# A change to a kernel

A Trainium2 kernel in raw Bass. Each change is traced through the code before it is run; then its result is given, and at the end why.

## The inputs

From the reference program:

~~~python
kernel_name = 'mk_xattn_ffn_d2_seqx_r4_e822e7'
~~~

The reference program's inputs, by name, type and shape:

~~~text
x: float32 [16, 512, 256]
ctx_1024: float32 [16, 64, 256]
mask_SxS2_bk0: bool [512, 64]
mask_BxS2_bk1: bool [16, 64]
L0_xattn_Wq: float32 [256, 256]
L0_xattn_bq: float32 [256]
L0_xattn_Wk: float32 [256, 256]
L0_xattn_bk: float32 [256]
L0_xattn_Wv: float32 [256, 256]
L0_xattn_bv: float32 [256]
L0_xattn_Wo: float32 [256, 256]
L0_xattn_bo: float32 [256]
L0_ffn_Wr: float32 [256, 8]
L0_ffn_br: float32 [8]
L0_ffn_W_up: float32 [4, 256, 682]
L0_ffn_b_up: float32 [4, 682]
L0_ffn_W_down: float32 [8, 682, 256]
L0_ffn_b_down: float32 [8, 256]
L1_xattn_wq: float32 [256, 256]
L1_xattn_bq: float32 [256]
L1_xattn_wk: float32 [256, 256]
L1_xattn_bk: float32 [256]
L1_xattn_wv: float32 [256, 256]
L1_xattn_bv: float32 [256]
L1_xattn_wo: float32 [256, 256]
L1_xattn_bo: float32 [256]
L1_ffn_Wg: float32 [8, 256, 256]
L1_ffn_Wu: float32 [8, 256, 256]
L1_ffn_Wd: float32 [8, 256, 256]
L1_ffn_Wr: float32 [256, 8]
L1_ffn_temperature: float32 [1]
~~~

## The kernel

This version passes the check below. Parts that the changes do not touch are left out, as marked.

~~~python
import math
from contextlib import ExitStack
import numpy as np
import concourse.bass as bass
from concourse import mybir
F32 = mybir.dt.float32
F32R = mybir.dt.float32r
BF16 = mybir.dt.bfloat16
F16 = mybir.dt.float16
I32 = mybir.dt.int32
U8 = mybir.dt.uint8
ALU = mybir.AluOpType
# ... lines 13 to 15 left out
B, S, D = 16, 512, 256
SK = 64
H, DH = 16, 16
KC = D // P
TT = S // P
HH = H // KC
NP = H // 2
NT = B * TT
# ... lines 24 to 58 left out
def layernorm_means(dve, xs, parts, stats, mv, sem, start, passed, before, mv_free):
# ... lines 60 to 67 left out
    dve.sem_inc(passed, 1)
# ... lines 69 to 71 left out
def layernorm_stats(dve, xs, parts, stats, mv, rstd, tmp, sem, start, passed, before=()):
# ... lines 73 to 80 left out
    dve.sem_inc(passed, 1)
# ... lines 82 to 87 left out
    var, guess, y = tmp[:, 0, cols], tmp[:, 1, cols], rstd[:, cols]
    dve.tensor_scalar(var, mv[:, cols, 1], LN_EPS, None, ALU.add).then_inc(sem, 1)
# ... lines 90 to 94 left out
    dve.tensor_scalar(y.bitcast(I32), guess.bitcast(I32), -1.0, RSQRT_MAGIC, ALU.mult, ALU.add).then_inc(sem, 1)
    n += 1
    for k in range(NEWTON):
        dve.wait_ge(sem, start + n)
        dve.scalar_tensor_tensor(guess, y, -0.5, y, ALU.mult, ALU.mult).then_inc(sem, 1)
        n += 1
        dve.wait_ge(sem, start + n)
        dve.tensor_tensor(guess, guess, var, ALU.mult).then_inc(sem, 1)
        n += 1
        dve.wait_ge(sem, start + n)
        dve.scalar_tensor_tensor(y, guess, 1.5, y, ALU.add, ALU.mult).then_inc(sem, 1)
# ... lines 106 to 114 left out
def constant_parts(sc, const):
# ... lines 116 to 125 left out
    def selectors(pool):
# ... lines 127 to 144 left out
        pool.tensor_tensor(half_sums[:, :], headmask[:, 0:HH // 2], headmask[:, HH // 2:HH], ALU.add).then_inc(made, 1)
        pool.wait_ge(made, 8 + PAIR_ROWS)
        pool.tensor_tensor(evenodd[:, :], half_sums[:, 0:2], half_sums[:, 2:4], ALU.add).then_inc(made, 1)
# ... lines 148 to 151 left out
def alloc_shared(nc, ctx):
# ... lines 153 to 160 left out
    shared["turned"] = sc.sb("turned", [P, 4, P], side="right")
# ... lines 162 to 164 left out
def setup_parts(sc, const, kv, w, psum, v_bank, V_BANKS, shared, layer):
# ... lines 166 to 171 left out
    turned, turned_out, turned_twice = sc.sem("ctx_turned"), sc.sem("ctx_turned_out"), sc.sem("ctx_turned_twice")
# ... lines 173 to 208 left out
    def turn_context(pe):
        pe.wait_ge(ctx_loaded, 16)
        for c in range(KC):
            for n in range(NC8):
                t = pe.transpose(psum[:, 2 * c + n // 4, (n % 4) * P:(n % 4 + 1) * P], ctx_in[:, n, c * P:(c + 1) * P],
                                 const["ident"][:, :])
                if n % 4 == 3:
                    t.then_inc(turned, 1)
# ... lines 217 to 236 left out
    def context_out(act):
        for n in range(2 * KC):
            act.wait_ge(turned, n + 1)
# ... lines 240 to 257 left out
    def keys_out(dve, i):
# ... lines 259 to 262 left out
        dve.scalar_tensor_tensor(kv["kT_lo"][:, m, cols], psum[:, 4 + i, :], kv["bk"][:, m:m + 1],
                                 kv["kT_hi"][:, m, cols].bitcast(F32), ALU.add, ALU.subtract).then_inc(k_out, 1)
# ... lines 265 to 274 left out
    def key_pads(dve):
        dve.tensor_scalar(kv["pad"][:, :], pad32[:, :].bitcast(U8), BIG, None, ALU.mult)
    def values_out(dve, b):
# ... lines 278 to 280 left out
        for a in range(2):
# ... lines 282 to 284 left out
            dve.tensor_tensor(kv["v"][rows, b, :, 0:DH], heads, bias, ALU.add).then_inc(v_out, 1)
# ... lines 286 to 289 left out
def router_scores(sc, const, logits, psum, shared, br, w_next):
    names = ("bias", "top", "total", "score", "by_e", "turned", "same_e", "cand")
    bias, top, total, score, by_e, turned, same_e, cand = (shared[n] for n in names)
# ... lines 293 to 323 left out
    def stages(dve):
# ... lines 325 to 332 left out
        def centre(part):
# ... lines 334 to 337 left out
            then(dve.tensor_tensor(x, logits[:, tiles, :], bias[:, :].unsqueeze(1).to_broadcast([P, t.shape[1], E]), ALU.add))
            then(dve.tensor_reduce(t, x, AX.X, ALU.max))
            dve.tensor_tensor(x, x, over_e(t), ALU.subtract).then_inc(centred, 1)
        def divide(part):
# ... lines 342 to 344 left out
            then(dve.tensor_reduce(t, x, AX.X, ALU.add))
            then(dve.reciprocal(t, t))
            then(dve.tensor_tensor(x, x, over_e(t), ALU.mult))
# ... lines 348 to 350 left out
        def turned_out():
            dve.sem_inc(all_by_e, 1)
            then(dve.memset(cand[:, :], 1 << TOP_BIT))
            dve.wait_ge(by_e_turned, 1)
            then(dve.tensor_copy(turned[:, :, :], psum[:, 0, :].rearrange("p (r q) -> p r q", r=4)))
        return centre, divide, by_expert, turned_out
    return dict(load_bias=load_bias, load_next=load_next, all_loaded=all_loaded, same_expert=same_expert, exp=exp, turn=turn, stages=stages)
def attention(nc, const, kv, psum, src, dst, dst_normed, dst_turned, logits_all, setup_of=None, scores_of=None, opening_of=None):
    masked = kv["masked"]
    ident = const["ident"]
    with ExitStack() as ctx:
        sc = Scope(nc, ctx, kv["name"], const)
        x_in = sc.sb("x_in", [P, 2, TT, D])
        x_bias = sc.sb("x_bias", [P, 2, TT, D])
        x_new = sc.sb("x_new", [P, 2, TT, D])
        normed = sc.sb("normed", [P, TT, D])
# ... lines 367 to 381 left out
        rstd, shift = sc.sb("rstd", [P, 2 * TT]), sc.sb("shift", [P, 2 * TT])
        tmp = sc.sb("ln_tmp", [P, 2, 2 * TT])
        minus_half = sc.sb("minus_half", [P, 2 * TT])
        mask_cur = sc.sb("mask_cur", [P, 2, S], BF16) if masked else None
# ... lines 386 to 388 left out
        shifted, rooted, halves_made = sc.sem("shifted"), sc.sem("rooted"), sc.sem("halves_made")
        norm_in, norm_out = sc.sem("norm_in"), sc.sem("norm_out")
# ... lines 391 to 394 left out
        turned, turned_hi, turned_lo = sc.sem("turned"), sc.sem("turned_hi"), sc.sem("turned_lo")
# ... lines 396 to 407 left out
        cleared, passed = sc.sem("cleared"), sc.sem("passed")
# ... lines 409 to 423 left out
        def there(b):
            return not isinstance(b, int) or 0 <= b < B
# ... lines 426 to 434 left out
        def _(sp):
            def load(b, p, half):
                after(sp, norm_in, done(TT, b - 1, 0))
                after(sp, bias_done, b - 1)
                sp.dma_start(x_in[:, p, :, :], src[bass.ds(b, 1), :, :].rearrange("o (t p) d -> p (o t) d", p=P)).then_inc(x_loaded[p], 16)
            def store_x(b, p, half):
                sp.wait_ge(x_ready, done(KC, b, KC))
                sp.dma_start(dst[bass.ds(b, 1), :, :].rearrange("o (t p) d -> p (o t) d", p=P), x_new[:, p, :, :]).then_inc(stored[p], 16)
            def store_normed(b, p, half):
                if dst_normed is None:
                    if isinstance(b, int) and b == B - 1:
                        sp.wait_ge(tile_out, TT)
                    else:
                        sp.wait_ge(new_out, b + 1)
                    sp.dma_start(dst_turned[bass.ds(b, 1), :, :, :].rearrange("o c p s -> p (o c) s"), newT[:, p, :, :]).then_inc(kept[p], 16)
                    return
                sp.wait_ge(norm_out, done(TT, b, TT))
                sp.dma_start(dst_normed[bass.ds(b, 1), :, :].rearrange("o (t p) d -> p (o t) d", p=P),
                             normed_new[:, p, :, :]).then_inc(kept[p], 16)
            def body(b, p, half):
                if opening and isinstance(b, int) and b == B - 3:
                    sp.wait_ge(kept[0], 16)
                    opening["load_first"](sp)
                if opening and isinstance(b, int) and b == B - 1:
                    opening["load_second"](sp)
                if there(b - 1):
                    store_x(b - 1, 1 - p, half + p - 1)
                if there(b + 3):
                    load(b + 3, 1 - p, half + 1 + p)
                if dst_turned is None and there(b - 1):
                    store_normed(b - 1, 1 - p, half + p - 1)
                if dst_turned is not None and there(b - 2):
                    store_normed(b - 2, p, half - 1)
            def close(n):
                if opening:
                    opening["load_third"](sp)
                if dst_turned is not None:
                    store_normed(n - 2, 0, B // 2 - 1)
                store_x(n - 1, 1, B // 2 - 1)
                store_normed(n - 1, 1, B // 2 - 1)
            if setup:
                setup["load"](sp, lambda: load(0, 0, 0), lambda: load(1, 1, 0))
            else:
                for b in range(2):
                    load(b, b, 0)
            load(2, 0, 1)
            if scored:
                scored["load_bias"](sp)
                scored["load_next"](sp, setup["v_out"], setup["split_lo"])
            batches(sp, body, close)
            if scored:
                scored["all_loaded"](sp)
            for p in range(2):
                sp.wait_ge(stored[p], 16 * (B // 2))
                sp.wait_ge(kept[p], 16 * (B // 2))
        @block.gpsimd
        def _(pool):
            if setup:
                setup["identity"](pool)
                setup["clear"](pool)
                setup["selectors"](pool)
            if scored:
                scored["same_expert"](pool)
            if opening:
                opening["expert_order"](pool)
            pool.memset(s_max[:, :, :, :], 0.0).then_inc(cleared, 1)
            pool.memset(minus_half[:, :], -0.5).then_inc(halves_made, 1)
            pool.wait_ge(halves_made, 1)
            def roots(b):
                ahead, new = there(b + 2), there(b - 1)
                pool.wait_ge(ln, ln_start(b) + mean_steps(ahead + new))
                if ahead:
                    after(pool, norm_in, done(TT, b + 2, 0))
                if new:
                    after(pool, norm_out, done(TT, b - 1, 0))
                pool.sem_inc(passed, 1)
                cols = slice(0 if ahead else TT, 2 * TT if new else TT)
                r, s = rstd[:, cols], shift[:, cols]
                pool.tensor_scalar(r, mv[:, cols, 1], LN_EPS, None, ALU.add).then_inc(rooted, 1)
                pool.wait_ge(rooted, b * 3 + 1)
                pool.tensor_tensor(r, r, minus_half[:, cols], ALU.pow).then_inc(rooted, 1)
# ... lines 516 to 521 stand in the diff
                at_start = isinstance(b, int) and b == 0
                after(pool, av_made, done(KC, b - 1, 0))
                if isinstance(b, int) and b == 1:
                    pool.wait_ge(shifted, 1)
                if at_start:
                    pool.wait_ge(norm_in, TT)
                    if setup:
                        pool.wait_ge(setup["made"], setup["made_all"])
                        pool.wait_ge(setup["k_out"], 2 * KC)
                pool.sem_inc(passed, 1)
                if not (at_start and setup):
                    own_values(b, p)
                after(pool, st_made, done(NP, b - 1, 0))
                own = const["evenodd"][:, :].unsqueeze(1).unsqueeze(3).to_broadcast([P, KC, 2, SK])
                for out, k in ((kb_hi, kv["kT_hi"]), (kb_lo, kv["kT_lo"])):
                    cols = k[:, :, bass.ds(b * SK, SK)].bitcast(F32).unsqueeze(2).to_broadcast([P, KC, 2, SK])
                    pool.tensor_tensor(out[:, p, :, :, :], cols, own, ALU.mult).then_inc(kb_ready, 1)
            def input_bias(b, p, half):
                at_start = isinstance(b, int) and b == 0
                pool.wait_ge(x_loaded[p], 16 * (half + 1))
                after(pool, x_ready, done(KC, b - 1, 0))
                bo = kv["bo"][:, :].unsqueeze(1).to_broadcast([P, TT, D])
                if at_start and setup:
                    pool.wait_ge(setup["small_loaded"], 5 * 16)
                pool.sem_inc(passed, 1)
                pool.tensor_tensor(x_bias[:, p, :, :], x_in[:, p, :, :], bo, ALU.add).then_inc(bias_done, 1)
            def body(b, p, half):
                if there(b + 1):
# ... lines 550 to 555 stand in the diff
            input_bias(0, 0, 0)
            if setup:
                pool.wait_ge(setup["v_out"], 2 * B)
                own_values(0, 0)
            batches(pool, body, roots)
        @block.tensor
        def _(pe):
            def turn_input(b, p):
                pe.wait_ge(norm_in, done(TT, b, TT))
                after(pe, lg_out, b - 3)
                for c in range(KC):
                    for t in range(TT):
                        m = pe.transpose(psum[:, c, t * P:(t + 1) * P], normed[:, t, c * P:(c + 1) * P], ident[:, :])
                m.then_inc(turned, 1)
            def queries(b, p):
                pe.wait_ge(turned_lo, b + 1)
                for m in range(KC):
                    for c in range(KC):
                        cols = slice(m * P, (m + 1) * P)
                        q = three_passes(pe, psum[:, m, :], kv["wq_hi"][:, c, cols], kv["wq_lo"][:, c, cols],
                                         nT_hi[:, c, :], nT_lo[:, c, :], c == 0, c == KC - 1)
                    q.then_inc(q_made, 1)
            def masks(p):
                for t in range(TT):
                    for j in range(PAIR_ROWS):
                        keys = slice(j % 2 * SK, (j % 2 + 1) * SK)
                        pe.matmul(psum[:, 2 + j, t * P:(t + 1) * P], mask_cur[keys, p, t * P:(t + 1) * P], const["keysel"][keys, :, :],
                                  start=t == 0, stop=False)
            def maxima(b, p, c):
                pe.wait_ge(q_hi, done(KC, b, c + 1))
                if c == 0:
                    pe.wait_ge(kb_ready, done(2, b, 2))
                    after(pe, max_ready, b)
                    after(pe, exp_done, done(NP, b - 1, NP))
                    if masked:
                        pe.wait_ge(mask_ready, b + 1)
                else:
                    pe.wait_ge(s_taken, done(2 * KC, b, 2 * c))
                if masked and not (c == 0 and isinstance(b, int) and b == 0):
                    masks(p)
                for t in range(TT):
                    for j in range(PAIR_ROWS):
                        rows = slice(j * ROWS, (j + 1) * ROWS)
                        m = pe.matmul(psum[:, 2 + j, t * P:(t + 1) * P], qT_hi[rows, p, c, t * P:(t + 1) * P],
                                      kb_hi[rows, p, c, :, :], start=not masked, stop=not masked or t == TT - 1)
                m.then_inc(s_made, 1)
            def turn_maxima(b):
                pe.wait_ge(s_taken, done(2 * KC, b, 2 * KC))
                after(pe, av_taken, done(KC, b - 1, 1))
                if there(b - 3):
                    pe.wait_ge(new_out, b - 2)
                for t in range(TT):
                    m = pe.transpose(psum[:, 1, t * P:(t + 1) * P], s_max[:, t, :, :].rearrange("p j r -> p (j r)"), ident[:, :])
                m.then_inc(max_turned, 1)
            def scores(b, p, c):
                if c == 0:
                    pe.wait_ge(q_lo, done(KC, b, KC))
                else:
                    pe.wait_ge(exp_done, done(NP, b, c * PAIR_ROWS))
                quarters = [(psum[:, 2 + j, :], slice(j * ROWS, (j + 1) * ROWS)) for j in range(PAIR_ROWS)]
                for out, rows in quarters:
                    pe.matmul(out, kb_hi[rows, p, c, :, :], qT_hi[rows, p, c, :], start=True, stop=False)
                for out, rows in quarters:
                    pe.matmul(out, kb_hi[rows, p, c, :, :], qT_lo[rows, p, c, :], start=False, stop=False)
                for out, rows in quarters:
                    pe.matmul(out, kb_lo[rows, p, c, :, :], qT_hi[rows, p, c, :], start=False, stop=False)
                if c == 0:
                    pe.wait_ge(max_ready, b + 1)
                for out, rows in quarters:
                    m = pe.matmul(out, const["negsel"][rows, c, :], maxT[rows, :], start=False, stop=not masked)
                    if not masked:
                        m.then_inc(st_made, 1)
                if masked:
                    for j, (out, rows) in enumerate(quarters):
                        keys = slice(j % 2 * SK, (j % 2 + 1) * SK)
                        pe.matmul(out, const["keysel"][keys, :, :], mask_cur[keys, p, :], start=False, stop=True).then_inc(st_made, 1)
            def weighted_values(b, p, r):
                pe.wait_ge(exp_done, done(NP, b, (r + 1) * PAIR_ROWS))
                if r == 0:
                    pe.wait_ge(v_ready, b + 1)
# ... lines 636 to 638 left out
                pe.sem_inc(av_begun, 1)
# ... lines 640 to 645 left out
            def turn_values(b, r):
                pe.wait_ge(av_copied, done(2 * KC, b, 2 * r + 2))
                if r == 0 and there(b + 1):
                    pe.wait_ge(q_lo, done(KC, b + 1, KC))
                elif r == 0:
# ... lines 651 to 680 left out
            def body(b, p, half):
                nxt = there(b + 1)
                scores(b, p, 0)
                if nxt:
                    turn_input(b + 1, 1 - p)
                if there(b - 1):
# ... lines 687 to 689 left out
                if nxt:
                    queries(b + 1, 1 - p)
                    maxima(b + 1, 1 - p, 0)
# ... lines 693 to 695 left out
                if nxt:
                    maxima(b + 1, 1 - p, 1)
                if there(b - 2):
# ... lines 699 to 701 left out
                if there(b - 2):
                    route(b - 2, p, 0)
                if nxt:
                    turn_maxima(b + 1)
                if there(b - 2):
# ... lines 707 to 741 left out
            def set_up_and_first():
# ... lines 743 to 754 left out
                maxima(0, 0, 0)
                for b in range(8, 12):
                    setup["values"](pe, b)
                maxima(0, 0, 1)
# ... lines 759 to 768 left out
            else:
# ... lines 770 to 773 left out
                masks(0)
                unread(pe, psum[:, 7, :], const["ident16"], 2)
                queries(0, 0)
                for c in range(KC):
                    maxima(0, 0, c)
                    if c == 0:
                        unread(pe, psum[:, 7, :], const["ident16"], 5)
                turn_maxima(0)
            batches(pe, body, close)
        @block.scalar
        def _(act):
            def input_hi(b, p):
                act.wait_ge(turned, b + 1)
                after(act, q_made, done(KC, b, 0))
                act.activation(nT_hi[:, :, :], psum[:, 0:KC, :], ACT.Copy).then_inc(turned_hi, 1)
            def queries_hi(b, p, m):
                act.wait_ge(q_made, done(KC, b, m + 1))
                act.activation(qT_hi[:, p, m, :], psum[:, m, :], ACT.Identity, bias=kv["bq"][:, m:m + 1]).then_inc(q_hi, 1)
            def exps(b, pairs):
                if 0 in pairs:
                    after(act, av_made, done(KC, b, 0))
                for j in pairs:
                    act.wait_ge(st_made, done(NP, b, j + 1))
                    act.activation(probs[:, j, :], psum[:, 2 + j % PAIR_ROWS, :], ACT.Exp, scale=DH ** -0.5).then_inc(exp_done, 1)
            def values_copy(b, r):
                act.wait_ge(av_made, done(KC, b, r + 1))
                after(act, a_turned, b)
                after(act, lg_turned, b - 2)
                for a in range(2):
                    act.activation(av_raw[:, r, a, :], psum[:, 6 + a, :], ACT.Copy).then_inc(av_copied, 1)
            def maxima_copy(b):
                act.wait_ge(max_turned, b + 1)
                after(act, st_made, done(NP, b, 0))
                act.activation(maxT[:, :], psum[:, 1, :], ACT.Copy).then_inc(max_ready, 1)
            def new_copy(b, p, half, bank):
                act.wait_ge(new_turned, b + 1)
                after(act, lg_made, b)
                if dst_turned is not None:
                    after(act, kept[p], half * 16)
                act.activation(newT[:, p, :, :], psum[:, bank:bank + KC, :], ACT.Copy).then_inc(new_out, 1)
            def input_norm(b, p):
                act.wait_ge(shifted, b)
                after(act, turned, b)
                for t in range(TT):
                    act.activation(normed[:, t, :], x_in[:, p, t, :], ACT.Identity, bias=shift[:, t:t + 1],
                                   scale=rstd[:, t:t + 1]).then_inc(norm_in, 1)
            def new_norm(b, p, half):
                act.wait_ge(shifted, b + 3)
                if dst_normed is not None:
                    after(act, kept[p], half * 16)
                after(act, new_turned, b - 1)
                for t in range(TT):
                    act.activation(normed_new[:, p, t, :], x_new[:, p, t, :], ACT.Identity, bias=shift[:, TT + t:TT + t + 1],
                                   scale=rstd[:, TT + t:TT + t + 1]).then_inc(norm_out, 1)
            def logits_rows(b, bank):
                act.wait_ge(lg_made, b + 1)
                after(act, lg_turned, b)
                act.activation(by_row[:, :], psum[:, bank, 0:P], ACT.Copy).then_inc(lg_copied, 1)
            def attention_hi(b):
                act.wait_ge(a_turned, b + 1)
                after(act, o_made, done(KC, b, 0))
                for c in range(KC):
                    act.activation(aT_hi[:, c, :], psum[:, 6 + c, :], ACT.Copy).then_inc(a_hi, 1)
            def body(b, p, half):
                ends = opening and not there(b + 1)
                if ends:
                    opening["high_parts"](act, range(0, 3))
                exps(b, range(0, 2))
                if there(b + 1):
                    input_hi(b + 1, 1 - p)
                exps(b, range(2, 4))
                if ends:
                    opening["rows_hi"](act)
                    opening["sigmoid_exp"](act)
                exps(b, range(4, 8))
                if there(b + 1):
                    queries_hi(b + 1, 1 - p, 0)
                values_copy(b, 0)
                if there(b + 1):
                    queries_hi(b + 1, 1 - p, 1)
# ... lines 854 to 861 stand in the diff
                    opening["distance_exps"](act)
                if there(b - 2):
                    new_copy(b - 2, p, half - 1, 0)
                attention_hi(b)
                if there(b - 2):
                    logits_rows(b - 2, 0)
                if there(b + 1):
                    maxima_copy(b + 1)
                if scored and not there(b + 1):
                    scored["exp"](act, 0)
            def close(n):
                new_copy(n - 2, 0, B // 2 - 1, 4)
                logits_rows(n - 2, 4)
                new_norm(n - 1, 1, B // 2 - 1)
                if scored:
                    scored["exp"](act, 1)
            if setup:
                setup["context_out"](act)
                setup["high_parts"](act)
            input_hi(0, 0)
            for m in range(KC):
                queries_hi(0, 0, m)
            input_norm(1, 1)
            maxima_copy(0)
            batches(act, body, close)
        @block.vector
        def _(dve):
            def mask_of(b, p):
                after(dve, st_made, done(NP, b - 1, 0))
                dve.tensor_scalar(mask_cur[:, p, :], kv["mask"][:, :], kv["pad"][:, bass.ds(b, 1)], -BIG,
                                  ALU.mult, ALU.add).then_inc(mask_ready, 1)
            def layernorms(b, p, half, ahead_of_new=None):
                ahead, new = there(b + 2), there(b - 1)
                def before_input():
                    dve.wait_ge(x_loaded[p], half * 16 + 32)
                def before_new():
                    ahead_of_new()
                    dve.wait_ge(x_ready, done(KC, b - 1, KC))
                kinds = [(x_in[:, p, :, :], 0, before_input)] * ahead + [(x_new[:, 1 - p, :, :], 1, before_new)] * new
                xs, parts, before = zip(*kinds)
                layernorm_means(dve, xs, parts, stats, mv, ln, ln_start(b), passed, before, lambda: dve.wait_ge(shifted, b + 1))
            def first_norm():
                for t in range(TT):
                    dve.tensor_scalar(normed[:, t, :], x_in[:, 0, t, :], mv[:, t, 0:1], rstd[:, t:t + 1],
                                      ALU.subtract, ALU.mult).then_inc(norm_in, 1)
            def second_stats():
                dve.wait_ge(norm_in, TT)
                layernorm_stats(dve, [x_in[:, 1, :, :]], [0], stats, mv, rstd, tmp, ln, ln_steps(1), passed, [lambda: dve.wait_ge(x_loaded[1], 16)])
                dve.wait_ge(ln, 2 * ln_steps(1))
                second_shift(0)
            def second_shift(col):
                cols = slice(col, col + TT)
                dve.scalar_tensor_tensor(shift[:, 0:TT], mv[:, cols, 0], -1.0, rstd[:, cols], ALU.mult, ALU.mult).then_inc(shifted, 1)
            def input_lo(b):
                dve.wait_ge(turned_hi, b + 1)
                dve.tensor_tensor(nT_lo[:, :, :], psum[:, 0:KC, :], nT_hi[:, :, :].bitcast(F32), ALU.subtract).then_inc(turned_lo, 1)
            def queries_lo(b, p, m):
                dve.wait_ge(q_hi, done(KC, b, m + 1))
                dve.scalar_tensor_tensor(qT_lo[:, p, m, :], psum[:, m, :], kv["bq"][:, m:m + 1],
                                         qT_hi[:, p, m, :].bitcast(F32), ALU.add, ALU.subtract).then_inc(q_lo, 1)
            def maxima(b, c, half):
                if half == 0:
                    if c == 0:
                        after(dve, max_turned, b)
                    dve.wait_ge(s_made, done(KC, b, c + 1))
                s = psum[:, 2:2 + PAIR_ROWS, half * 2 * P:(half + 1) * 2 * P].rearrange("p j (t a k) -> p t j a k", a=2, k=SK)
                dve.tensor_reduce(s_max[:, 2 * half:2 * half + 2, :, 2 * c:2 * c + 2], s, AX.X, ALU.max).then_inc(s_taken, 1)
            def normalise(b, r):
                if r == 0:
                    after(dve, a_turned, b)
                dve.wait_ge(av_turned, done(KC, b, r + 1))
                av = psum[:, 6 * r:6 * r + 2, :].rearrange("p k (n c) -> p (k n) c", c=SLOT)
                dve.reciprocal(recip[:, r, :], av[:, :, DH]).then_inc(av_recip, 1)
                dve.wait_ge(av_recip, done(KC, b, r + 1))
                dve.tensor_tensor(att[:, r, :, :].rearrange("p t (n c) -> p (t n) c", c=DH), av[:, :, 0:DH],
                                  recip[:, r, :].unsqueeze(2).to_broadcast([P, NT // 2, DH]), ALU.mult).then_inc(av_taken, 1)
            def router_copy(b, bank):
                dve.wait_ge(lg_turned, b + 1)
                rows = psum[:, bank, P:2 * P].rearrange("p (t e) -> p t e", e=SLOT)[:, :, 0:E]
                dve.tensor_copy(logits_all[:, bass.ds(b * TT, TT), :], rows).then_inc(lg_out, 1)
            def last_router_copy(b):
                dve.wait_ge(lg_made, b + 1)
                dve.tensor_copy(logits_all[:, bass.ds(b * TT, TT), :], psum[:, 6, 0:TT * SLOT].rearrange("p (t e) -> p t e", e=SLOT)[:, :, 0:8]).then_inc(lg_out, 1)
            def attention_lo(b):
                for c in range(KC):
                    dve.wait_ge(a_hi, done(KC, b, c + 1))
                    dve.tensor_tensor(aT_lo[:, c, :], psum[:, 6 + c, :], aT_hi[:, c, :].bitcast(F32), ALU.subtract).then_inc(a_lo, 1)
            def residual(b, p, half):
                dve.wait_ge(bias_done, b + 1)
                after(dve, stored[p], half * 16)
                after(dve, norm_out, done(TT, b, 0))
                for n in range(KC):
                    dve.wait_ge(o_made, done(KC, b, n + 1))
                    tiles = slice(2 * n, 2 * n + 2)
                    dve.tensor_tensor(x_new[:, p, tiles, :], psum[:, 6 + n, :].rearrange("p (t d) -> p t d", d=D),
                                      x_bias[:, p, tiles, :], ALU.add).then_inc(x_ready, 1)
            def body(b, p, half):
                nxt = there(b + 1)
                ends = opening and not nxt
                if ends:
                    divide()
                    opening["low_parts"](dve, range(0, 3))
                if masked and nxt:
                    mask_of(b + 1, 1 - p)
                def ahead_of_new():
                    if nxt:
                        input_lo(b + 1)
                    if there(b - 1):
                        residual(b - 1, 1 - p, half + p - 1)
                if there(b - 1):
                    layernorms(b, p, half, ahead_of_new)
# ... lines 973 to 983 stand in the diff
                        inhibit()
                        distances()
                        opening["rows_lo"](dve)
                        opening["low_parts"](dve, range(3, 4))
                    elif ends:
                        opening["low_parts"](dve, range(4, 6))
                        in_zone()
                if nxt:
                    for r in range(2):
                        maxima(b + 1, 1, r)
                elif scored:
                    centre(0)
                attention_lo(b)
                if there(b - 2):
                    router_copy(b - 2, 0)
                if scored and not nxt:
                    divide(0)
                if ends:
                    nearest()
            def last_copies(p):
                if dst_turned is not None:
                    dve.wait_ge(kept[p], 16 * (B // 2 - 1))
                for t in range(TT):
                    dve.wait_ge(tile_turned, t + 1)
                    rows = slice(t * P, (t + 1) * P)
                    dve.tensor_copy(newT[:, p, :, rows], psum[:, 4 + t % 2, 0:KC * P].rearrange("p (c s) -> p c s", c=KC)).then_inc(tile_out, 1)
            def close(n):
                layernorms(n, 0, B // 2, lambda: residual(n - 1, 1, B // 2 - 1))
                if scored:
                    by_expert(0)
                if opening:
                    second()
                router_copy(n - 2, 4)
                last_copies(1)
                last_router_copy(n - 1)
                if scored:
                    dve.wait_ge(lg_out, B)
                    centre(1)
                    divide(1)
                    by_expert(1)
                    turned_out()
            if scored:
                centre, divide, by_expert, turned_out = scored["stages"](dve)
            if opening:
                divide, inhibit, distances, in_zone, nearest, second = opening["stages"](dve)[:6]
            if masked:
                mask_of(0, 0)
            if setup:
                layernorm_stats(dve, [x_in[:, p, :, :] for p in range(2)], [0, 1], stats, mv, rstd, tmp, ln, 0, passed,
                                [lambda: dve.wait_ge(x_loaded[0], 16), lambda: dve.wait_ge(x_loaded[1], 16)])
                dve.wait_ge(ln, ln_steps(2))
            else:
                layernorm_stats(dve, [x_in[:, 0, :, :]], [0], stats, mv, rstd, tmp, ln, 0, passed, [lambda: dve.wait_ge(x_loaded[0], 16)])
                dve.wait_ge(ln, ln_steps(1))
            first_norm()
            if setup:
                setup["context_twice"](dve)
                for i in range(2 * KC):
                    setup["keys_out"](dve, i)
                setup["query_rest"](dve)
                setup["output_rest"](dve)
            input_lo(0)
            if setup:
                for b in range(0, 4):
                    setup["values_out"](dve, b)
            if setup:
                dve.tensor_copy(rstd[:, 0:TT], rstd[:, TT:2 * TT])
                second_shift(TT)
            else:
                second_stats()
            for m in range(KC):
                queries_lo(0, 0, m)
            dve.wait_ge(cleared, 1)
            for c in range(KC):
                if setup:
                    for b in range(4 + 4 * c, 8 + 4 * c):
                        setup["values_out"](dve, b)
                for half in range(2):
                    maxima(0, c, half)
            if setup:
# ... lines 1064 to 1066 left out
def alloc_layer(sc, masked):
    kv = {"masked": masked, "name": sc.phase}
# ... lines 1069 to 1076 left out
    if masked:
# ... lines 1078 to 1083 left out
PER_LANE = TOPK // P
# ... lines 1085 to 1114 left out
def route_expert_choice(nc, const, psum, shared, rows_dram, idx, signs, setup_of, past):
    with ExitStack() as ctx:
        sc = Scope(nc, ctx, "choice", const)
        score, by_e, turned, same_e, cand = (shared[n] for n in ("score", "by_e", "turned", "same_e", "cand"))
# ... lines 1119 to 1122 left out
        before, minus_ones = sc.sb("before", [P, P], BF16), sc.sb("minus_ones", [P, P], BF16)
# ... lines 1124 to 1135 left out
        passed = sc.sb("passed", [P, E, PER_LANE, NT], F16)
# ... lines 1137 to 1202 left out
        def _(pe):
            for i in range(TOP_BIT + 1):
# ... lines 1205 to 1208 left out
                elif i < SETUP_ITEMS:
# ... lines 1210 to 1232 left out
        def _(dve):
# ... lines 1234 to 1241 left out
            for i in range(TOP_BIT + 1):
                dve.tensor_scalar(hits[:, :], turned[:, :, :].rearrange("p r q -> p (r q)"), cand[:, :].bitcast(F32), 0.0,
                                  ALU.is_ge, ALU.add, accum_out=count[:, :]).then_inc(hit, 1)
# ... lines 1245 to 1247 left out
                elif 0 <= item < SETUP_ITEMS:
                    setup["values_out"](dve, item - 2 * KC)
                elif item == SETUP_ITEMS:
                    setup["query_rest"](dve)
                elif item == SETUP_ITEMS + 1:
                    setup["output_rest"](dve)
                elif item == SETUP_ITEMS + 2:
                    setup["key_masks"](dve)
                elif item == SETUP_ITEMS + 3:
# ... lines 1257 to 1259 left out
                dve.tensor_scalar(drop[:, :], psum[:, 1, 0:1], float(TOPK), float(tried), ALU.is_lt, ALU.mult).then_inc(decided, 1)
# ... lines 1261 to 1270 left out
            with nc.allow_low_precision(reason="a count of at most 64 is exact in 16 bits"):
                dve.tensor_reduce(above_count[:, :], above[:, :, :], AX.X, ALU.add).then_inc(flagged, 1)
            dve.wait_ge(made, CONSTANTS)
            dve.wait_ge(ties_ranked, 1)
            then(dve.tensor_tensor_scan(tie_run[:, :, :].rearrange("p e t -> p (e t)"), keep_on[:, :, :].rearrange("p e t -> p (e t)"),
                                        psum[:, 5, :], 0.0, ALU.mult, ALU.add))
            then(dve.scalar_tensor_tensor(chosen[:, :, :], by_expert_and_tile(6), TIED - 1.0 - TOPK, tie_run[:, :, :], ALU.add, ALU.is_lt))
            dve.tensor_tensor_scan(row_run[:, :, :].rearrange("p e t -> p (e t)"), keep_on[:, :, :].rearrange("p e t -> p (e t)"),
                                   chosen[:, :, :].rearrange("p e t -> p (e t)"), 0.0, ALU.mult, ALU.add).then_inc(row_run_made, 1)
# ... lines 1280 to 1283 left out
            for g in range(2):
                own = slice(g * HALF_E, (g + 1) * HALF_E)
                dve.wait_ge(row_copied, (g + 1) * HALF_E)
                dve.tensor_tensor(passed[:, own, :, :], row_of[:, own, :, :], own_rank[:, :, :].unsqueeze(1).to_broadcast([P, HALF_E, PER_LANE, NT]),
# ... lines 1288 to 1290 left out
            then(dve.tensor_tensor(passed_half[:, :, :, :], passed[:, :, :, 0:NT // 2], passed[:, :, :, NT // 2:], ALU.add))
            then(dve.tensor_tensor(passed_quarter[:, :, :, :], passed_half[:, :, :, 0:NT // 4], passed_half[:, :, :, NT // 4:], ALU.add))
            then(dve.tensor_reduce(tile_of[:, :, :], passed_quarter[:, :, :, :], AX.X, ALU.add))
            then(dve.scalar_tensor_tensor(idx[:, :, :], tile_of[:, :, :], float(P), row_of[:, :, :, NT - 1], ALU.mult, ALU.add))
# ... lines 1295 to 1302 left out
def expert_choice_mixture(nc, const, psum, idx, signs, x, x_normed, w_up, b_up, w_down):
    with ExitStack() as ctx:
# ... lines 1305 to 1323 left out
        turned, xT_hi_made, xT_ready = sc.sem("turned"), sc.sem("xT_hi_made"), sc.sem("xT_ready")
# ... lines 1325 to 1328 left out
        cleared, passed, bu_copied = sc.sem("cleared"), sc.sem("passed"), sc.sem("bu_copied")
# ... lines 1330 to 1349 left out
        def _(pool):
            def pass_wait():
                pool.sem_inc(passed, 1)
            def gather(e, i, h):
# ... lines 1354 to 1360 left out
                after(pool, turned, e * 2 + h - 3)
# ... lines 1362 to 1366 left out
            def add(e, i, h):
# ... lines 1368 to 1373 left out
                for t in range(HT):
# ... lines 1375 to 1377 left out
                    pool.indirect_dma_start(x, at, y[:, h, t, :], None, compute_op=ALU.add).then_inc(added[h], 16)
            def body(q, last):
                e = q * EP
                for i in range(EP):
                    for h in range(2):
                        if not last:
                            gather(e + EP + i, i, h)
                        add(e + i, i, h)
# ... lines 1386 to 1392 left out
        def _(pe):
            def turn(g, j, q):
# ... lines 1395 to 1399 left out
                m.then_inc(turned, 1)
# ... lines 1401 to 1483 left out
        def _(dve):
            def rows_lo(g, j, e, q):
# ... lines 1486 to 1488 left out
                dve.wait_ge(turned, g + 1)
# ... lines 1490 to 1498 left out
            def down_weights(e, i):
# ... lines 1500 to 1502 left out
                dve.scalar_tensor_tensor(last, wd[:, FC - 1, :], is_rest[:, 0:1], last.bitcast(F32), ALU.mult, ALU.subtract).then_inc(wd_ready, 1)
# ... lines 1504 to 1518 left out
            def outputs(g, p, j, u):
                dve.wait_ge(gates_copied, g + 1)
                dve.wait_ge(added[p], u * (16 * HT))
                for t in range(HT):
                    dve.wait_ge(down_made[p], done(HT, u, t // 2 * 2 + 2))
                    dve.tensor_scalar(y[:, p, t, :], psum[:, 6 + t // 2, (t % 2) * D:(t % 2 + 1) * D],
                                      gates[:, j, t:t + 1], None, ALU.mult).then_inc(y_made, 1)
# ... lines 1526 to 1573 left out
def zone_router(sc, name, logits, temp, order, weight, tiles, bufs):
# ... lines 1575 to 1588 left out
    def stages(dve):
# ... lines 1590 to 1595 left out
        def divide():
            dve.tensor_scalar(inh[:, :, :], logits[:, tiles, :], temp[:, 0:1], None, ALU.mult).then_inc(divided, 1)
        def inhibit():
            x = inh[:, :, :]
            dve.wait_ge(exps, 1)
            then(dve.tensor_scalar(x, x, 1.0, None, ALU.add))
            then(dve.reciprocal(x, x))
        def distances():
            x, z = inh[:, :, :], zone[:, :, :]
            then(dve.tensor_scalar(z, x, GOLDEN_LOWER, None, ALU.is_ge))
            then(dve.scalar_tensor_tensor(z, x, GOLDEN_UPPER, z, ALU.is_le, ALU.mult))
            then(dve.tensor_scalar(x, x, GOLDEN_CENTER, None, ALU.subtract))
            then(dve.scalar_tensor_tensor(dist[:, :, :], x, -1.0, x, ALU.mult, ALU.max))
            dve.sem_inc(dist_made, 1)
        def in_zone():
            t = total[:, :]
            dve.wait_ge(exps, 2)
            then(dve.tensor_tensor(w, w, zone[:, :, :], ALU.mult))
            then(dve.tensor_reduce(t, w, AX.X, ALU.add))
            then(dve.tensor_scalar(lone[:, :], t, TINY, None, ALU.is_lt))
            then(dve.tensor_scalar(keep[:, :], lone[:, :], -1.0, 1.0, ALU.mult, ALU.add))
        def largest(left):
# ... lines 1618 to 1621 left out
            then(dve.tensor_tensor(k, k, keys, ALU.mult))
            then(dve.tensor_reduce(most, k, AX.X, ALU.max))
            then(dve.tensor_tensor(f, k, over_e(most), ALU.is_equal))
        def nearest():
            dve.wait_ge(exps, 3)
            largest(near)
            then(dve.scalar_tensor_tensor(hit[:, :, :], flag[:, :, :], -2.0, near[:, :, :], ALU.mult, ALU.add))
            then(dve.tensor_copy(picked[:, :, :], flag[:, :, :]))
        def second():
            largest(hit)
            then(dve.tensor_tensor(picked[:, :, :], picked[:, :, :], flag[:, :, :], ALU.add))
        def fallback():
            x, t = near[:, :, :], total[:, :]
            then(dve.tensor_tensor(x, x, picked[:, :, :], ALU.mult))
            then(dve.tensor_reduce(t, x, AX.X, ALU.add))
            then(dve.tensor_scalar(t, t, TINY, None, ALU.max))
            then(dve.reciprocal(t, t))
            then(dve.tensor_tensor(t, t, lone[:, :], ALU.mult))
            then(dve.tensor_tensor(x, x, over_e(t), ALU.mult))
        def normalise():
            t = total[:, :]
            then(dve.tensor_tensor(w, w, over_e(keep[:, :]), ALU.mult))
            then(dve.tensor_tensor(w, w, near[:, :, :], ALU.add))
            then(dve.tensor_reduce(t, w, AX.X, ALU.add))
            then(dve.tensor_scalar(t, t, TINY, None, ALU.max))
            then(dve.reciprocal(t, t))
            then(dve.tensor_tensor(w, w, over_e(t), ALU.mult))
# ... lines 1649 to 1722 left out
def zone_mixture(nc, const, psum, logits, opened, opening, x, x_turned, w_gate, w_up, w_down, out):
    RAW = 6
    with ExitStack() as ctx:
# ... lines 1726 to 1801 left out
        def _(pe):
# ... lines 1803 to 1830 left out
            def steps(r, last, first):
                for p in range(2):
                    b = r * 2 + p
                    for e in range(E):
                        if e < E - 1:
                            gate_up(b, p, e + 1, first and p == 0)
                        elif not (last and p == 1):
# ... lines 1838 to 1883 left out
        def _(dve):
# ... lines 1885 to 1887 left out
            def add(b, p, e, r):
# ... lines 1889 to 1893 left out
                for t in range(TT):
                    if t % 2 == 0:
                        dve.wait_ge(down_made, n * 2 + t // 2 + 1)
                    dve.scalar_tensor_tensor(acc[:, p, t, :], psum[:, 4 + t // 2, (t % 2) * D:(t % 2 + 1) * D],
                                             weight[:, bass.ds(b * TT + t, 1), e], acc[:, p, t, :], ALU.mult, ALU.add).then_inc(acc_made, 1)
            def hidden(b, p, e):
# ... lines 1900 to 1903 left out
                dve.tensor_tensor(hid[:, :, :], act_gate[:, :, :], psum[:, 2:4, :], ALU.mult).then_inc(up_out, 1)
# ... lines 1905 to 1908 left out
            def steps(r, last, first):
                for p in range(2):
                    b = r * 2 + p
                    for e in range(E):
# ... lines 1913 to 1923 left out
                        add(b, p, e, r)
# ... lines 1925 to 1928 left out
            def routing(e):
                if e == 0:
                    divide()
                elif e == 1:
                    inhibit()
                elif e == 2:
                    distances()
                elif e == 3:
                    in_zone()
                elif e == 4:
                    nearest()
                elif e == 5:
                    second()
                elif e == 6:
# ... lines 1943 to 2039 left out
~~~

## The check

Each version is built for the chip and then run in the instruction-level simulator with its race detector on. The run must end, and the outputs must be finite and agree with the reference within bounds. A version can fail by a data race, a semaphore race, a deadlock, NaN or inf, wrong values, a read of memory that it has not written, or a refusal by the build. The simulator fills memory that was never written with NaN and refuses most reads of bytes that still belong to an earlier tile.

## Change 1, to the kernel above

~~~diff
--- before.py
+++ after.py
@@ -516,6 +516,13 @@
                 pool.tensor_scalar(s, mv[:, cols, 0], -1.0, None, ALU.mult).then_inc(rooted, 1)
                 pool.wait_ge(rooted, b * 3 + 3)
                 pool.tensor_tensor(s, s, r, ALU.mult).then_inc(shifted, 1)
+            def input_norm(b, p):
+                pool.wait_ge(shifted, b)
+                pool.wait_ge(turned, b)
+                pool.sem_inc(passed, 1)
+                for t in range(TT):
+                    pool.tensor_scalar(normed[:, t, :], x_in[:, p, t, :], rstd[:, t:t + 1], shift[:, t:t + 1],
+                                       ALU.mult, ALU.add).then_inc(norm_in, 1)
             def own_values(b, p):
                 pool.tensor_copy(v_cur[:, p, :, :], kv["v"][:, bass.ds(b, 1), :, :].rearrange("p o j c -> p (o j) c")).then_inc(v_ready, 1)
             def input_side(b, p, half):
@@ -550,6 +557,8 @@
                     input_side(b + 1, 1 - p, half + p)
                 if there(b + 2) or there(b - 1):
                     roots(b)
+                if there(b + 2):
+                    input_norm(b + 2, p)
                 if there(b + 1):
                     input_bias(b + 1, 1 - p, half + p)
             input_side(0, 0, 0)
@@ -854,8 +863,6 @@
                 values_copy(b, 1)
                 if ends:
                     opening["high_parts"](act, range(3, 6))
-                if there(b + 2):
-                    input_norm(b + 2, p)
                 if there(b - 1):
                     new_norm(b - 1, 1 - p, half + p - 1)
                 if ends:
@@ -973,11 +980,15 @@
                 else:
                     layernorms(b, p, half)
                     ahead_of_new()
-                if nxt:
+                if nxt and masked:
                     for m in range(KC):
                         queries_lo(b + 1, 1 - p, m)
                     for r in range(2):
                         maxima(b + 1, 0, r)
+                elif nxt:
+                    for m in range(KC):
+                        queries_lo(b + 1, 1 - p, m)
+                        maxima(b + 1, 0, m)
                 for r in range(KC):
                     normalise(b, r)
                     if ends and r == 0:
~~~

### Trace

1. The diff, hunk by hunk.
- Hunk 1 adds a Pool `input_norm(b, p)`: waits on `shifted` and `turned`, a `passed` increment, then TT = 4 `tensor_scalar` instructions from `x_in[:, p, t, :]` to `normed[:, t, :]`, with `rstd` and `shift` columns t as scalars, each incrementing `norm_in`.
- Hunk 2 calls it in Pool's `body` as `input_norm(b + 2, p)`, between `roots(b)` and `input_bias(b + 1, ...)`.
- Hunk 3 removes the ACT body's call. The ACT function stays, with its opening call `input_norm(1, 1)`.
- Hunk 4 keeps the DVE order when masked. Otherwise it alternates `queries_lo(b + 1, 1 - p, m)` with `maxima(b + 1, 0, m)`: PSUM banks 0 and 1, and banks 2 onward; semaphores `q_lo` and `s_taken`.

2. Is the Pool arithmetic right and legal? `roots` writes `r` as (var + eps) to the power -0.5, and `s` as -mean times `r`. The new instruction gives x * rstd + shift, the same affine as ACT Identity with scale and bias. All operands are SBUF tiles, so the Trainium skill's rule that GpSimd cannot reach PSUM (PSUM page) is kept. The scalars are [P, 1] columns of two tiles allocated alike, without a dtype argument. Rounding becomes two steps in place of one fused step, about 1e-7 relative. The outputs are compared within bounds, though a router near a tie could in principle notice.

3. Are `rstd` and `shift` ready? Before the loop `shifted` is 1, from `second_shift`. `roots(b)` adds one, so `roots(0)` brings it to 2 and `roots(7)` to 9. The new wait uses its argument: at b = 0 it asks 2, at b = 7 it asks 9, at b = 13 it asks 15. Each is the increment of the shift product just issued. That product follows `pool.wait_ge(rooted, b * 3 + 3)`, which covers `r` too. The wait also covers the warning that consecutive Pool instructions are no barrier between cores.

4. Can the next `roots` overwrite the scalars while a normalisation reads them? `roots(b)` holds `after(pool, norm_in, done(TT, b + 2, 0))`. From its uses, `done(n, b, k)` is n*b + k. At b = 1 that is 12: DVE's 4, ACT's 4, and Pool's 4 for batch 2. The writes therefore follow completion of the Pool reads, not just their issue. ACT's `new_norm` reads columns TT and up, protected by the unchanged `norm_out` wait.

5. Is `x_in` loaded, and kept? For batch b + 2 in slot p, DVE's `before_input` waits `x_loaded[p]` at `half * 16 + 32`; its means raise `ln`, and `roots(b)` waits for the count covering them. That chain reaches Pool before the new read. The replacement load of batch b + 4 is issued in SP's body b + 1 and waits `norm_in` at 4(b + 3), the last of the four new reads. At b = 0, load(4) waits for 12. Closed both ways.

6. `normed` has one buffer. At b = 0 Pool writes batch 2 after `pool.wait_ge(turned, 2)`. `turn_input(1)` raises `turned` to 2 on its last transpose, and TensorE matmuls complete in program order. `turn_input(1)` itself waited `norm_in` >= 8, so ACT's four writes for batch 1 are complete as well. At b = 13 Pool asks `turned` >= 15, so batch 14 has been turned before batch 15 is written. No write meets a pending transpose.

7. Three engines now increment `norm_in`: could a wait be met by the wrong ones? DVE gives 1 to 4. ACT's opening call waits `turned` at 1, after `turn_input(0)` saw 4. Pool's first waits `turned` at 2, after PE saw 8. The phases cannot overlap. SP's and Pool's waits at 8 need both earlier phases, since Pool's batch 2 cannot start until 8 is reached. Later increments all come from Pool. There is no mixed count.

8. Does Pool block in a cycle? At b = 0, `roots(0)` needs DVE's means of batch 2. Then `turned` >= 2 needs PE's `scores(0, 0, 0)` followed by `turn_input(1)`. These need `max_ready` 1 and `norm_in` 8, from ACT's opening calls, still present. `kb_ready` for batch 1 comes from `input_side(1)`, issued before the new wait. In a middle body, `roots(b)` already waits on means that run `ahead_of_new`, including `input_lo(b + 1)`, which depends on `turned` reaching b + 2; so the new `turned` wait is already satisfied.

9. The delayed `input_bias(b + 1)` is needed by the load of b + 3 and by `residual(b + 1)`. The first feeds DVE's `layernorms(b + 1)` in the next body; the second runs in DVE body b + 2. Neither stands before `turned` = b + 2 or `shifted` = b + 2. In body 14 there is no new call, and batch 15 was normalised in body 13. No cycle forms.

10. Which orders went with the ACT block? Its waits were `shifted` and `turned`. `new_norm(b - 1)` carries its own `act.wait_ge(shifted, b + 3)`, which with that argument is b + 2. `new_copy`, `attention_hi`, `logits_rows` and `maxima_copy` each wait on their producers. `input_hi(b + 2)` waits `turned` and `q_made`. Nothing rode on the removed call.

11. Now the DVE order. KC = 256 // 128 = 2, so m = 0, 1 covers both query banks and both halves of `maxima(b, c, half)` with c = 0. Half 0 waits `max_turned` and `s_made`; half 1 follows it on the same queue. Exactly two `s_taken` and two `q_lo` increments remain per trip.

12. Could `q_lo`'s second increment, now behind half 0, be needed before `s_made`? PE prints `queries(b + 1, 1 - p)` directly followed by `maxima(b + 1, 1 - p, 0)`. The latter waits `q_hi` at its first count, `kb_ready`, `max_ready` and `exp_done`, none of which needs `q_lo` of b + 1. ACT's `queries_hi(…, 0)` precedes `values_copy(b, 0)`. The call of `turn_values(b, 0)`, which waits both `q_lo` counts, is in omitted lines. It cannot precede `queries(b + 1)` even in the old order, and nothing stands between that and `maxima`. PE therefore reaches `s_made` first.

13. Does any reader of `s_taken` lose an order? PE's `maxima` with c = 1 waits two counts. The sequence q_lo 0, half 0, q_lo 1, half 1 means two counts still follow both `queries_lo`. `turn_maxima`, which writes bank 1, waits four. Before that, PE may write only banks 2 onward, and only after both halves have been read; DVE's read of bank 1 waits for `q_hi` and is disjoint from them. No bank collision is opened.

14. Weighing: no ordering, legality or count fault was met. The riskiest new access is Pool's overwrite of `normed`, closed by `pool.wait_ge(turned, b)` with argument b + 2. The remaining doubt is the hidden PE lines and rounding near router ties. The forecast is a pass.

Verdict before the run: it passes the check (chance of passing: 88 in 100).

### Result

The version passed the check. It also gave the right result on a Trainium2 chip.

## Why change 1 passed

A near version failed with a data race:

~~~text
RaceCondition: Single-core race (core 0)
READ(att0_shift) without proper synchronization with prior op WRITE(att0_shift) which is Pool instruction #42, but this READ is only synchronized with Pool instructions through #41.
Prior Instruction I-270 :  PL TensorTensor wait:S[att0_rooted]>=3 out=[dt.float32@att0_shift_set:[[8, 128], [1, 4]]] in=[dt.float32@att0_shift_set:[[8, 128], [1, 4]], dt.float32@att0_rstd_set:[[8, 128], [1, 4]]] op=AluOpType.mult  update:S[att0_shifted]++1
[cut]
~~~

From that version to this one:

~~~diff
--- before.py
+++ after.py
@@ -518,5 +518,5 @@
                 pool.tensor_tensor(s, s, r, ALU.mult).then_inc(shifted, 1)
             def input_norm(b, p):
-                pool.wait_ge(shifted, b - 1)
+                pool.wait_ge(shifted, b)
                 pool.wait_ge(turned, b)
                 pool.sem_inc(passed, 1)
~~~

The easiest place to break is the new Pool read of `shift[:, t:t + 1]`. The last line of `roots` writes that tile with `pool.tensor_tensor(s, s, r, ALU.mult).then_inc(shifted, 1)`, and `input_norm(b + 2, p)` follows on the same engine.

`second_shift` leaves `shifted` at 1 and `roots(0)` makes it 2. In body 0 the argument is 2, so `pool.wait_ge(shifted, b)` asks for 2, which only that product supplies.

The near version's `b - 1` asks for 1, a count met beforehand. Its message fits: the prior write is I-270, Pool instruction #42, which waits `att0_rooted` >= 3 (3 is `b * 3 + 3` at b = 0) and updates `att0_shifted`, while the read is synchronized only through #41. The reader's record is cut; it is likely the first added `tensor_scalar`.

The deciding rule is the message's: Pool program order alone does not synchronize this read with the Pool write. The wait on `rooted` before the product already covers `rstd`.

Of the other new Pool accesses, the writes of `normed` are held by `pool.wait_ge(turned, b)`, the next overwrite of `shift` and `rstd` by the `norm_in` wait in `roots`, and the reads of `x_in` by the `ln` wait in `roots`. This version also gave the right result on a chip; the near version on a chip is not run.

The trace in hindsight. The forecast was right. Step 3 decided it: the wait asks 2 at b = 0, and `roots(0)` supplies the second count. Step 14 ranks `normed` as the riskiest access; the near run broke at `shift` instead.

Step 13 is false in "PE may write only banks 2 onward, and only after both halves have been read". `new_copy(b - 2, p, half - 1, 0)` reads banks 0 and 1 after `new_turned`, and `turn_maxima` waits `new_out` for that same batch, so PE writes both banks before it. Those PE lines are left out, so their order against `queries_lo` was not shown.

Step 12 names an omitted call of `turn_values` but holds wherever that call stands: `queries` and `maxima` are printed next to each other, and the call waits for counts that can only follow `queries`. Step 11's two `s_taken` increments are those of the changed lines; a whole trip makes four. The pass settles the order left open in step 13, and the rounding doubt, for this run.

To carry over. When work moves onto the engine that produces its operand, check that its semaphore wait asks for the count the producing instruction itself adds, one trip by hand, since program order on Pool did not satisfy the race check here.
